# A change to a kernel

A Trainium2 kernel in Tile for eight cores. Each change is traced through the code before it is run; then its result is given, and at the end why.

## The inputs

From the reference program:

~~~python
kernel_name = 'mk_macaron_d2_jaxref_r8_523bbe'
~~~

The reference program's inputs, by name, type and shape, before any split over the cores:

~~~text
L0_attn_x: bfloat16 [2, 1024, 256]
L0_attn_w_qkv: bfloat16 [768, 256]
L0_attn_w_proj: bfloat16 [256, 256]
L0_ffn_w_fc: bfloat16 [640, 256]
L0_ffn_w_proj: bfloat16 [256, 640]
L1_attn_wq: bfloat16 [256, 256]
L1_attn_wk: bfloat16 [256, 64]
L1_attn_wv: bfloat16 [256, 64]
L1_attn_wo: bfloat16 [256, 256]
L1_ffn_w1: bfloat16 [1024, 256]
L1_ffn_b1: bfloat16 [1024]
L1_ffn_w2: bfloat16 [256, 1024]
L1_ffn_b2: bfloat16 [256]
~~~

## The kernel

This version passes the check below.

~~~python
import concourse.bass as bass
from concourse import mybir
F32 = mybir.dt.float32
BF = mybir.dt.bfloat16
I32 = mybir.dt.int32
ALU = mybir.AluOpType
ACT = mybir.ActivationFunctionType
AX = mybir.AxisListType
def input_shard_spec():
    return {}
def kernel(tc, ins, outs):
    nc = tc.nc
    out = outs[0]
    with (
        tc.sbuf_pool(name="const", bufs=1) as cpool,
        tc.sbuf_pool(name="work", bufs=2) as wpool,
        tc.psum_pool(name="psum", bufs=1) as pp,
    ):
        Kernel(tc, nc, ins, out, cpool, wpool, pp).run()
def steps(gens, order):
    for k in order.split():
        next(gens[k], None)
class Kernel:
    def __init__(self, tc, nc, ins, out, cpool, wpool, pp):
        self.tc, self.nc, self.ins, self.out = tc, nc, ins, out
        self.c, self.w, self.pp = cpool, wpool, pp
    def ct(self, shape, dt, name):
        return self.c.tile(shape, dt, name=name)
    def wt(self, shape, dt, name, bufs=2):
        return self.w.tile(shape, dt, name=name, tag=name, bufs=bufs)
    def big(self, shape, dt=F32):
        return self.pp.tile(shape, dt, name="big", tag="big", bufs=2)
    def st(self, shape, dt=F32):
        return self.pp.tile(shape, dt, name="st", tag="st", bufs=3)
    def pv(self, shape, dt=F32):
        return self.pp.tile(shape, dt, name="pv", tag="pv", bufs=1)
    def misc(self, shape, dt=F32):
        return self.st(shape, dt)
    def run(self):
        nc = self.nc
        E = mybir.EngineType
        self.loads()
        self.consts_a()
        xa, xb, x4 = {}, {}, {}
        yT = self.ct([128, 2, 16, 2, 8], BF, "yT")
        with self.tc.manual_schedule(engines={E.PE, E.DVE, E.Activation, E.Pool}):
            self.startup(xa)
            g = {
                "a": self.attn0(0, xa, yT), "b": self.attn0(1, xa, yT),
                "x": self.ffn0(self.x2[0], xb, 0, True), "y": self.ffn0(self.x2[1], xb, 1, True),
                "p": self.prep_ffn1(),
            }
            steps(g, "a b x y a b x y a b a b a b x y a b p a b x y a b a p b x y a b p a p b a b p a b")
            nc.scalar.activation(out=self.warm[:], in_=self.last_e, func=ACT.Gelu)
            g.update({"m": self.mid(0, yT, xb, x4), "n": self.mid(1, yT, xb, x4), "d": self.dummies()})
            steps(g, "p m n m n p m n p m n p m n p m n p m n d m n m n m n m n d m n m n m n m n m n")
            for k in g.values():
                for _ in k:
                    pass
            nc.scalar.activation(out=self.warm[:], in_=self.last_r, func=ACT.Exp)
        for t in range(2):
            self.exchange(t)
        with self.tc.manual_schedule(engines={E.PE}):
            self.attn1(x4)
    def mid(self, t, yT, xb, x4):
        x2 = yield from self.l0_proj(t, yT, xb)
        r = {}
        yield from self.ffn0(x2, r, 0)
        x = yield from self.ffn1(r[0], f"x4_{t}")
        x4[t] = x
        self.x4done.append(t)
        yield from self.kv_send(t, x)
    def dummies(self):
        while len(self.x4done) < 2:
            ps = self.pv([128, 512])
            for _ in range(6):
                self.nc.tensor.matmul(ps[:], lhsT=self.ident[:], rhs=self.w1T[:, 0, 0:512], start=True, stop=True)
            yield 0
    def startup(self, xa):
        nc = self.nc
        self.x4done = []
        self.consts_b()
        self.alloc_l1()
        s1 = self.abs_sum(self.wfc, "fc", False)
        s2 = self.abs_sum(self.wpr, "pr", False)
        self.wfcT = self.ct([128, 2, 640], BF, "wfcT")
        self.wprT = self.ct([128, 5, 256], BF, "wprT")
        self.wqkvT = self.ct([128, 2, 768], BF, "wqkvT")
        self.wqrep = self.ct([128, 2, 16, 8, 16], BF, "wqrep")
        am1, thr1 = self.thresholds(s1, 640 * 256, 1e-5, 0.7, "fc")
        self.ternary(self.wfc[:].rearrange("p a b -> p (a b)"), thr1)
        am2, thr2 = self.thresholds(s2, 640 * 256, 1e-5, 0.7, "pr")
        f = [self.ffn0(self.x1[t], xa, t) for t in range(2)]
        next(f[0])
        next(f[1])
        self.ternary(self.wpr[:].rearrange("p a b -> p (a b)"), thr2)
        for kt in range(2):
            self.transpose_kt(self.wfc, self.wfcT, [kt], self.st([128, 1, 640], BF))
        self.c0 = self.ct([128, 1], F32, "c0")
        nc.vector.tensor_scalar(out=self.c0[:], in0=am1[:], scalar1=am1[:, 0:1], scalar2=0.5, op0=ALU.mult, op1=ALU.mult)
        nc.vector.tensor_scalar(out=self.c0[:], in0=self.c0[:], scalar1=am2[:, 0:1], scalar2=None, op0=ALU.mult)
        next(f[0])
        next(f[1])
        next(f[0])
        self.transpose_kt(self.wpr, self.wprT, [0, 1, 2], self.st([128, 3, 256], BF))
        self.transpose_kt(self.wpr, self.wprT, [3, 4], self.pv([128, 2, 256], BF))
        next(f[1])
        next(f[0])
        for kt in range(2):
            self.transpose_kt(self.wqkv, self.wqkvT, [kt], self.st([128, 1, 768], BF))
        next(f[0])
        next(f[1])
        next(f[1])
        for kt in range(2):
            nc.vector.tensor_copy(
                out=self.wqrep[:, kt],
                in_=self.wqkvT[:, kt, 0:256].rearrange("p (i d) -> p i d", d=16).unsqueeze(2).broadcast_to([128, 16, 8, 16]),
            )
        self.prep_l1attn()
    def loads(self):
        nc = self.nc
        ins = {k: (a[:, :, :] if len(a.shape) == 3 else a[:, :] if len(a.shape) == 2 else a[:]) for k, a in self.ins.items()}
        x = ins["L0_attn_x"]
        def load(eng, name, key, shape, n=None):
            t = self.ct(shape, BF, name)
            src = ins[key] if n is None else ins[key].rearrange("(n p) d -> p n d", p=128)
            eng.dma_start(out=t[:], in_=src)
            return t
        sy, sc, g = nc.sync, nc.scalar, nc.gpsimd
        self.wfc = load(sy, "wfc", "L0_ffn_w_fc", [128, 5, 256], 5)
        self.wpr = load(sc, "wpr", "L0_ffn_w_proj", [128, 2, 640], 2)
        self.warm = self.ct([128, 1], F32, "warm")
        nc.vector.memset(self.warm[:], 0.0)
        nc.scalar.activation(out=self.warm[:], in_=self.warm[:], func=ACT.Exp)
        pid = sy.partition_id()
        b, cc = pid // 4, pid % 4
        xf = x.flatten_outer_dims()
        x1 = self.ct([128, 2, 256], BF, "x1")
        sy.dma_start(out=x1[:], in_=xf[bass.ds(pid * 256, 256), :].rearrange("(t p) d -> p t d", p=128))
        self.wqkv = load(sy, "wqkv", "L0_attn_w_qkv", [128, 6, 256], 6)
        xv = x.rearrange("b (i c t) d -> b c i t d", c=4, t=16)
        x2 = self.ct([128, 2, 256], BF, "x2")
        for t in range(2):
            src = xv[bass.ds(b, 1), bass.ds(cc, 1), t * 8 : (t + 1) * 8]
            sy.dma_start(out=x2[:, t, :], in_=src[0, 0])
        self.x1 = [x1[:, t, :] for t in range(2)]
        self.x2 = [x2[:, t, :] for t in range(2)]
        self.w1 = load(sy, "w1", "L1_ffn_w1", [128, 8, 256], 8)
        self.w2 = load(sy, "w2", "L1_ffn_w2", [128, 2, 1024], 2)
        self.wp0 = load(sy, "wp0", "L0_attn_w_proj", [128, 2, 256], 2)
        self.b1 = self.ct([128, 1024], BF, "b1")
        self.b2 = self.ct([128, 256], BF, "b2")
        nc.vector.memset(self.b1[:], 0.0)
        nc.vector.memset(self.b2[:], 0.0)
        sy.dma_start(out=self.b1[0:1, :], in_=ins["L1_ffn_b1"].unsqueeze(0))
        sy.dma_start(out=self.b2[0:1, :], in_=ins["L1_ffn_b2"].unsqueeze(0))
        self.wq = load(sy, "wq", "L1_attn_wq", [128, 2, 256], 2)
        self.wk = load(sy, "wk", "L1_attn_wk", [128, 2, 64], 2)
        self.wv = load(sy, "wv", "L1_attn_wv", [128, 2, 64], 2)
        self.wo = self.ct([64, 4, 256], BF, "wo")
        wov = ins["L1_attn_wo"].rearrange("(j h d) e -> h j d e", h=4, d=8)
        for h in range(4):
            sy.dma_start(out=self.wo[:, h, :], in_=wov[h])
    def iota(self, name, shape, pat, base=0, cm=0, dt=F32):
        return self._iota(name, shape, pat, base, cm, dt)
    def eq(self, name, shape, pat, col, dt=BF):
        r = self.iota(name + "_r", shape, pat)
        o = self.ct(shape, dt, name)
        self.nc.vector.tensor_scalar(out=o[:], in0=r[:], scalar1=col[:, 0:1], scalar2=None, op0=ALU.is_equal)
        return o
    def eqp(self, name, shape, pat, col, dt=BF):
        r = self.iota(name + "_r", shape, pat)
        o = self.ct(shape, dt, name)
        self.nc.gpsimd.tensor_scalar(out=o[:], in0=r[:], scalar1=col[:, 0:1], scalar2=None, op0=ALU.is_equal)
        return o
    def consts_a(self):
        v, g = self.nc.vector, self.nc.gpsimd
        self.pf = self.iota("pf", [128, 1], [[0, 1]], 0, 1)
        self.ident = self.eq("ident", [128, 128], [[1, 128]], self.pf)
        self.onesf = self.ct([128, 128], F32, "onesf")
        g.memset(self.onesf[:], 1.0)
        self.nhalf = self.ct([128, 1], F32, "nhalf")
        g.memset(self.nhalf[:], -0.5)
        pi = self.iota("pi", [128, 1], [[0, 1]], 0, 1, I32)
        def icol(name, s1, op0, s2=None, op1=None):
            a = self.ct([128, 1], I32, name + "_i")
            if op1 is None:
                v.tensor_scalar(out=a[:], in0=pi[:], scalar1=s1, scalar2=None, op0=op0)
            else:
                v.tensor_scalar(out=a[:], in0=pi[:], scalar1=s1, scalar2=s2, op0=op0, op1=op1)
            f = self.ct([128, 1], F32, name)
            v.tensor_copy(out=f[:], in_=a[:])
            return f
        self.ic = {}
        self.ic['p15'] = icol("p15", 15, ALU.bitwise_and)
        self.ic['pd16'] = icol("pd16", 4, ALU.logical_shift_right)
        self.ic['p31'] = icol("p31", 31, ALU.bitwise_and)
        self.ic['p24'] = icol("p24", 24, ALU.bitwise_and)
        self.ic['p16s'] = icol("p16s", 16, ALU.bitwise_and, 2, ALU.logical_shift_left)
    def consts_b(self):
        nc = self.nc
        v = g = nc.gpsimd
        p15 = self.ic['p15']
        pd16 = self.ic['pd16']
        self.maskA = self.eqp("maskA", [128, 256], [[1, 16], [0, 16]], p15)
        self.maskU = self.eqp("maskU", [128, 128], [[1, 8], [0, 16]], pd16)
        self.onesblk = self.eqp("onesblk", [128, 8], [[1, 8]], pd16)
        self.maskAf = self.eqp("maskAf", [128, 16], [[1, 16]], p15, F32)
        self.maskUf = self.eqp("maskUf", [128, 8], [[1, 8]], pd16, F32)
        self.p15 = p15
        p31 = self.ic['p31']
        p24 = self.ic['p24']
        p16s = self.ic['p16s']
        tq = self.ct([128, 1], F32, "tq")
        v.tensor_tensor(out=tq[:], in0=p15[:], in1=p16s[:], op=ALU.add)
        self.iq = self.eqp("iq", [128, 128], [[0, 4], [1, 32]], p31)
        def colmask(name, val):
            o = self.ct([128, 1], F32, name)
            v.tensor_scalar(out=o[:], in0=p24[:], scalar1=float(val), scalar2=None, op0=ALU.is_equal)
            return o
        self.mlK, self.mlQ, self.onesK = colmask("mlK", 8), colmask("mlQ", 16), colmask("onesK", 24)
        self.tq = tq
        self.wr = self.iota("wr", [128, 224], [[16, 7], [64, 2], [1, 16]], -48)
        self.ones1 = self.ct([128, 128], BF, "ones1")
        g.memset(self.ones1[:], 1.0)
    def consts_c(self):
        v = self.nc.vector
        pidv = v.partition_id()
        cc = pidv % 4
        self.negm = self.ct([128, 128], BF, "negm")
        v.tensor_scalar(out=self.negm[:], in0=self.wr[:, bass.ds(96 - cc * 32, 128)], scalar1=self.tq[:, 0:1], scalar2=-1e30, op0=ALU.is_gt, op1=ALU.mult)
        self.slot = (pidv // 4) * 4
    def _iota(self, name, shape, pat, base, cm, dt):
        t = self.ct(shape, dt, name)
        kw = {} if dt == I32 else {"allow_small_or_imprecise_dtypes": True}
        self.nc.gpsimd.iota(t[:], pattern=pat, base=base, channel_multiplier=cm, **kw)
        return t
    def abs_sum(self, w, name, on_act):
        nc = self.nc
        flat = w[:].rearrange("p a b -> p (a b)")
        tot = flat.shape[1]
        if not on_act:
            s = self.ct([128, 2], F32, name + "_s")
            hf = tot // 2
            nc.vector.tensor_reduce(out=s[:, 0:1], in_=flat[:, 0:hf], axis=AX.X, op=ALU.add, apply_absolute_value=True)
            junk = self.wt([128, 640], BF, "junk", 1)
            nc.scalar.activation(out=junk[:, :hf], in_=flat[:, hf:], func=ACT.Abs, accum_out=s[:, 1:2])
            return s
        nch = -(-tot // 640)
        step = tot // nch
        s = self.ct([128, nch], F32, name + "_sc")
        for i in range(nch):
            junk = self.wt([128, 640], BF, "junk", 1)
            nc.scalar.activation(out=junk[:, :step], in_=flat[:, i * step : (i + 1) * step], func=ACT.Abs, accum_out=s[:, i : i + 1])
        return s
    def thresholds(self, s, n, eps, k, name):
        nc = self.nc
        ps = self.st([128, 1])
        nch = s.shape[1]
        for i in range(nch):
            nc.tensor.matmul(ps[:], lhsT=self.onesf[:], rhs=s[:, i : i + 1], start=i == 0, stop=i == nch - 1)
        am = self.ct([128, 1], F32, name + "_am")
        nc.vector.tensor_scalar(out=am[:], in0=ps[:], scalar1=1.0 / n, scalar2=eps, op0=ALU.mult, op1=ALU.max)
        thr = self.ct([128, 2], F32, name + "_thr")
        nc.vector.tensor_scalar(out=thr[:, 0:1], in0=am[:], scalar1=k, scalar2=None, op0=ALU.mult)
        nc.vector.tensor_scalar(out=thr[:, 1:2], in0=am[:], scalar1=-k, scalar2=None, op0=ALU.mult)
        return am, thr
    def ternary(self, w, thr, on_pool=False):
        nc = self.nc
        n = w.shape[1]
        a = self.wt([128, 1280], BF, "tern_a", 2)
        b = self.wt([128, 1280], BF, "tern_b", 2)
        nc.vector.tensor_scalar(out=a[:, :n], in0=w, scalar1=thr[:, 0:1], scalar2=None, op0=ALU.is_gt)
        nc.vector.tensor_scalar(out=b[:, :n], in0=w, scalar1=thr[:, 1:2], scalar2=None, op0=ALU.is_lt)
        (nc.gpsimd if on_pool else nc.vector).tensor_tensor(out=w, in0=a[:, :n], in1=b[:, :n], op=ALU.subtract)
    def transpose_kt(self, w, o, kts, ps):
        nc = self.nc
        A = w.shape[1]
        for k, kt in enumerate(kts):
            for a in range(A):
                nc.tensor.transpose(ps[:, k, a * 128 : (a + 1) * 128], w[:, a, kt * 128 : (kt + 1) * 128], self.ident[:])
        nc.scalar.copy(out=o[:, kts[0] : kts[-1] + 1, :], in_=ps[:])
    def prep_ffn1(self):
        self.wp0T = self.ct([128, 2, 256], BF, "wp0T")
        self.w1T = self.ct([128, 2, 1024], BF, "w1T")
        self.w2T = self.ct([128, 8, 256], BF, "w2T")
        w1f, w2f = self.w1[:].rearrange("p a b -> p (a b)"), self.w2[:].rearrange("p a b -> p (a b)")
        s1 = self.abs_sum(self.w1, "w1", True)
        yield 0
        self.transpose_kt(self.wp0, self.wp0T, [0, 1], self.pv([128, 2, 256], BF))
        am1, thr1 = self.thresholds(s1, 1024 * 256, 1e-8, 0.5, "w1")
        yield 0
        for i in range(2):
            self.ternary(w1f[:, i * 1024 : (i + 1) * 1024], thr1, True)
        yield 0
        s2 = self.abs_sum(self.w2, "w2", True)
        yield 0
        am2, thr2 = self.thresholds(s2, 1024 * 256, 1e-8, 0.5, "w2")
        for i in range(2):
            self.ternary(w2f[:, i * 1024 : (i + 1) * 1024], thr2, True)
        yield 0
        for kt in range(2):
            self.transpose_kt(self.w1, self.w1T, [kt], self.pv([128, 1, 1024], BF))
            yield 0
        for q in range(2):
            self.transpose_kt(self.w2, self.w2T, [4 * q + k for k in range(4)], self.pv([128, 4, 256], BF))
            yield 0
    def prep_l1attn(self):
        nc = self.nc
        self.consts_c()
        for kt in range(2):
            for grp in range(2):
                src = self.wq[:, kt, grp * 128 : (grp + 1) * 128].rearrange("p (j h d) -> p h j d", j=4, h=4)
                srk = self.wk[:, kt, grp * 32 : (grp + 1) * 32].rearrange("p (j d) -> p j d", j=4)
                for rep in range(3):
                    nc.gpsimd.tensor_copy(out=self.wqA[:, kt, grp, :, :, rep * 8 : rep * 8 + 8], in_=src)
                    nc.gpsimd.tensor_copy(out=self.wkA[:, kt, grp, :, rep * 8 : rep * 8 + 8], in_=srk)
        nc.gpsimd.tensor_copy(out=self.wvP[:], in_=self.wv[:].rearrange("p k (j d) -> p k d j", d=8))
    def alloc_l1(self):
        g = self.nc.gpsimd
        self.wqA = self.ct([128, 2, 2, 4, 4, 32], BF, "wqA")
        self.wkA = self.ct([128, 2, 2, 4, 32], BF, "wkA")
        g.memset(self.wqA[:], 0.0)
        g.memset(self.wkA[:], 0.0)
        self.wvP = self.ct([128, 2, 8, 8], BF, "wvP")
        self.KT = self.ct([128, 2, 8, 128], BF, "KT")
        self.V = self.ct([128, 8, 8, 32], BF, "V")
        g.memset(self.V[:], 0.0)
        g.memset(self.V[:, :, :, 8:9], 1.0)
        self.Qt = [self.ct([128, 2, 512], BF, f"Qt{t}") for t in range(2)]
        self.KV = [self.ct([128, 3, 128], BF, f"KV{t}") for t in range(2)]
        self.KVall = [self.ct([128, 8, 384], BF, f"KVall{t}") for t in range(2)]
        self.Mst = [self.ct([128, 4, 128], BF, f"Mst{i}") for i in range(4)]
        for m in self.Mst:
            g.memset(m[:], 0.0)
        for t in range(2):
            g.memset(self.KV[t][64:128, 2, :], 0.0)
    def stats(self, x):
        nc = self.nc
        st = self.wt([128, 6], F32, "bnst", 6)
        nc.vector.bn_stats(out=st[:], in_=x)
        mv = self.wt([128, 2], F32, "bnmv", 6)
        nc.vector.bn_aggr(out=mv[:], in_=st[:])
        return mv
    def rstd(self, mv, name="rs"):
        nc = self.nc
        rs = self.wt([128, 1], F32, name, 4)
        ve = self.wt([128, 1], F32, name + "_v", 4)
        nc.vector.tensor_scalar(out=ve[:], in0=mv[:, 1:2], scalar1=1e-5, scalar2=None, op0=ALU.add)
        nc.gpsimd.tensor_tensor(out=rs[:], in0=ve[:], in1=self.nhalf[:], op=ALU.pow)
        return rs
    def tr2(self, xn, copy=None):
        nc = self.nc
        ps = self.st([128, 2, 128], BF)
        for kt in range(2):
            nc.tensor.transpose(ps[:, kt, :], xn[:, kt * 128 : (kt + 1) * 128], self.ident[:])
        xnT = self.wt([128, 2, 128], BF, "xnT", 4)
        (copy or nc.vector.tensor_copy)(out=xnT[:], in_=ps[:])
        return xnT
    def ln(self, x):
        nc = self.nc
        mv = self.stats(x)
        rs = self.rstd(mv)
        xn = self.wt([128, 256], BF, "xn", 4)
        nc.vector.tensor_scalar(out=xn[:], in0=x, scalar1=mv[:, 0:1], scalar2=rs[:, 0:1], op0=ALU.subtract, op1=ALU.mult)
        return xn
    def center(self, x):
        mv = self.stats(x)
        xn = self.wt([128, 256], BF, "xn", 4)
        self.nc.vector.tensor_scalar(out=xn[:], in0=x, scalar1=mv[:, 0:1], scalar2=None, op0=ALU.subtract)
        return xn, mv
    def inv_var(self, mv, scale):
        nc = self.nc
        r2 = self.wt([128, 1], F32, "r2", 6)
        nc.vector.tensor_scalar(out=r2[:], in0=mv[:, 1:2], scalar1=1e-5, scalar2=None, op0=ALU.add)
        nc.vector.reciprocal(out=r2[:], in_=r2[:])
        nc.vector.tensor_scalar(out=r2[:], in0=r2[:], scalar1=scale, scalar2=None, op0=ALU.mult)
        return r2
    def ffn0(self, x, res, key, side=False):
        nc = self.nc
        xn, mv = self.center(x)
        yield 0
        xnT = self.tr2(xn, nc.scalar.copy if side else None)
        yield 0
        h = self.big([128, 5, 128])
        for n in range(5):
            for kt in range(2):
                nc.tensor.matmul(h[:, n, :], lhsT=self.wfcT[:, kt, n * 128 : (n + 1) * 128], rhs=xnT[:, kt, :], start=kt == 0, stop=kt == 1)
        r = self.wt([128, 5, 128], BF, "ffr")
        nc.scalar.activation(out=r[:], in_=h[:], func=ACT.Relu)
        yield 0
        r2 = self.wt([128, 5, 128], BF, "ffr2")
        if side:
            nc.scalar.activation(out=r2[:], in_=r[:], func=ACT.Square)
        else:
            nc.vector.tensor_tensor(out=r2[:], in0=r[:], in1=r[:], op=ALU.mult)
        sc = self.inv_var(mv, self.c0[:, 0:1])
        yield 0
        y = self.st([128, 256])
        for n in range(5):
            nc.tensor.matmul(y[:], lhsT=r2[:, n, :], rhs=self.wprT[:, n, :], start=n == 0, stop=n == 4)
        xo = self.wt([128, 256], F32, "xres", 6)
        nc.vector.scalar_tensor_tensor(out=xo[:], in0=y[:], scalar=sc[:, 0:1], in1=x, op0=ALU.mult, op1=ALU.add)
        res[key] = xo[:]
        yield 0
    def ffn1(self, x, name):
        xn = self.ln(x)
        h = self.ffn1_bias()
        yield 0
        xnT = self.tr2(xn)
        yield 0
        return (yield from self.ffn1_core(x, xnT, h, name, F32, 0))
    def ffn1_bias(self):
        h = self.big([128, 8, 128])
        for n in range(8):
            self.nc.tensor.matmul(h[:, n, :], lhsT=self.b1[:, n * 128 : (n + 1) * 128], rhs=self.ones1[:], start=n % 4 == 0, stop=False, skip_group_check=True)
        return h
    def ffn1_core(self, x, xnT, h, name, odt, gap):
        nc = self.nc
        r = self.wt([128, 8, 128], BF, "f1r")
        for hf in range(2):
            for n in range(hf * 4, hf * 4 + 4):
                for kt in range(2):
                    nc.tensor.matmul(h[:, n, :], lhsT=self.w1T[:, kt, n * 128 : (n + 1) * 128], rhs=xnT[:, kt, :], start=False, stop=kt == 1, skip_group_check=True)
            nc.scalar.activation(out=r[:, hf * 4 : hf * 4 + 4, :], in_=h[:, hf * 4 : hf * 4 + 4, :], func=ACT.Gelu)
            self.last_r = r[:, 7, 0:1]
            yield gap
        y = self.st([128, 256])
        nc.tensor.matmul(y[:], lhsT=self.ones1[:], rhs=self.b2[:], start=True, stop=False)
        for n in range(8):
            nc.tensor.matmul(y[:], lhsT=r[:, n, :], rhs=self.w2T[:, n, :], start=False, stop=n == 7)
        xo = self.ct([128, 256], odt, name)
        nc.vector.scalar_tensor_tensor(out=xo[:], in0=y[:], scalar=0.5, in1=x, op0=ALU.mult, op1=ALU.add)
        yield gap
        return xo[:]
    def attn0(self, t, xa, yT):
        nc = self.nc
        xn, mv = self.center(xa[t])
        yield 0
        xnT = self.tr2(xn)
        yield 0
        W = self.wqkvT
        kv = self.st([128, 512])
        kps, vps = kv[:, 0:256].rearrange("p (a b) -> p a b", a=2), kv[:, 256:512]
        for jt in range(2):
            for kt in range(2):
                nc.tensor.matmul(kps[:, jt, :], lhsT=W[:, kt, 256 + jt * 128 : 256 + (jt + 1) * 128], rhs=xnT[:, kt, :], start=kt == 0, stop=kt == 1)
        for kt in range(2):
            nc.tensor.matmul(vps, lhsT=xnT[:, kt, :], rhs=W[:, kt, 512:768], start=kt == 0, stop=kt == 1)
        KTt = self.wt([128, 2, 128], BF, "a0k")
        nc.scalar.copy(out=KTt[:], in_=kps)
        Vt = self.wt([128, 16, 16], BF, "a0v")
        nc.scalar.copy(out=Vt[:].rearrange("p a b -> p (a b)"), in_=vps)
        yield 0
        Vx = self.wt([128, 16, 16, 16], BF, "a0vx")
        mA = self.maskA[:].rearrange("p (a d) -> p a d", a=16)
        def vx(eng, a0, a1):
            eng.tensor_tensor(
                out=Vx[:, :, a0:a1, :],
                in0=Vt[:].unsqueeze(2).broadcast_to([128, 16, a1 - a0, 16]),
                in1=mA[:, a0:a1, :].unsqueeze(1).broadcast_to([128, 16, a1 - a0, 16]), op=ALU.mult,
            )
        Q = self.wt([128, 16, 128], BF, "a0q")
        for half in range(2):
            qps = self.big([128, 8, 128])
            for i8 in range(8):
                i = half * 8 + i8
                for kt in range(2):
                    lhs = self.wqrep[:, kt, i].rearrange("p j d -> p (j d)")
                    nc.tensor.matmul(qps[:, i8, :], lhsT=lhs, rhs=xnT[:, kt, :], start=kt == 0, stop=kt == 1)
            nc.scalar.copy(out=Q[:, half * 8 : (half + 1) * 8, :], in_=qps[:])
            vx(*((nc.gpsimd, 8, 13) if half == 0 else (nc.vector, 0, 4)))
            yield 0
        sps = self.st([128, 16, 16])
        for half in range(2):
            for jt in range(2):
                pr = self.wt([128, 8, 128], BF, "a0p", 4)
                nc.vector.tensor_tensor(
                    out=pr[:],
                    in0=Q[:, half * 8 : (half + 1) * 8, :],
                    in1=KTt[:, jt, :].unsqueeze(1).broadcast_to([128, 8, 128]),
                    op=ALU.mult,
                )
                for i8 in range(8):
                    nc.tensor.matmul(sps[:, half * 8 + i8, jt * 8 : (jt + 1) * 8], lhsT=pr[:, i8, :], rhs=self.onesblk[:], start=True, stop=True)
            yield 0
            if half == 0:
                for a in range(13, 16):
                    nc.scalar.activation(out=Vx[:, :, a, :], in_=Vt[:], func=ACT.Copy, scale=self.maskAf[:, a : a + 1])
                rs = self.rstd(mv, "rs0")
                r2q = self.inv_var(mv, 0.25)
                yield 0
        vx(nc.vector, 4, 8)
        m = self.wt([128, 16], F32, "a0m")
        nc.vector.tensor_reduce(out=m[:], in_=sps[:], axis=AX.X, op=ALU.max)
        s = self.wt([128, 16, 16], F32, "a0s")
        nc.vector.tensor_tensor(out=s[:], in0=sps[:], in1=m[:].unsqueeze(2).broadcast_to([128, 16, 16]), op=ALU.subtract)
        yield 0
        e = self.wt([128, 16, 16], F32, "a0e")
        nc.scalar.activation(out=e[:], in_=s[:], func=ACT.Exp, scale=r2q[:, 0:1])
        self.last_e = e[:, 0, 0:1]
        yield 0
        l = self.wt([128, 16], F32, "a0l")
        nc.vector.tensor_reduce(out=l[:], in_=e[:], axis=AX.X, op=ALU.add)
        nc.vector.reciprocal(out=l[:], in_=l[:])
        nc.vector.tensor_scalar(out=l[:], in0=l[:], scalar1=rs[:, 0:1], scalar2=None, op0=ALU.mult)
        P = self.wt([128, 16, 16], BF, "a0P")
        nc.vector.tensor_tensor(out=P[:].rearrange("p j i -> p i j"), in0=e[:], in1=l[:].unsqueeze(2).broadcast_to([128, 16, 16]), op=ALU.mult)
        R = self.wt([128, 16, 8, 16], BF, "a0R")
        for u in (6, 7):
            nc.scalar.activation(out=R[:, :, u, :], in_=P[:], func=ACT.Copy, scale=self.maskUf[:, u : u + 1])
        nc.vector.tensor_tensor(
            out=R[:, :, 0:6, :],
            in0=P[:].unsqueeze(2).broadcast_to([128, 16, 6, 16]),
            in1=self.maskU[:].rearrange("p (u i) -> p u i", u=8)[:, 0:6].unsqueeze(1).broadcast_to([128, 16, 6, 16]),
            op=ALU.mult,
        )
        yield 0
        ops = self.st([128, 2, 8, 16])
        for half in range(2):
            for j in range(16):
                nc.tensor.matmul(
                    ops[:, half].rearrange("p u i -> p (u i)"),
                    lhsT=Vx[:, j, half * 8 : (half + 1) * 8, :].rearrange("p a d -> p (a d)"),
                    rhs=R[:, j].rearrange("p u i -> p (u i)"),
                    start=j == 0,
                    stop=j == 15,
                )
        for half in range(2):
            nc.scalar.copy(out=yT[:, half, :, t, :], in_=ops[:, half].rearrange("p u i -> p i u"))
        yield 0
    def l0_proj(self, t, yT, xb):
        nc = self.nc
        z = self.st([128, 256])
        for half in range(2):
            nc.tensor.matmul(
                z[:],
                lhsT=yT[:, half, t * 8 : (t + 1) * 8].rearrange("p i a b -> p (i a b)"),
                rhs=self.wp0T[:, half, :],
                start=half == 0,
                stop=half == 1,
            )
        xo = self.wt([128, 256], F32, "xres", 6)
        nc.vector.tensor_tensor(out=xo[:], in0=z[:], in1=xb[t], op=ALU.add)
        yield 0
        return xo[:]
    def kv_send(self, t, x):
        nc, tc = self.nc, self.tc
        xn = self.ln(x)
        yield 0
        xnT = self.tr2(xn)
        yield 0
        kps = self.st([128, 3, 128])
        for grp in range(2):
            for kt in range(2):
                nc.tensor.matmul(kps[:, grp, :], lhsT=self.wkA[:, kt, grp].rearrange("p j r -> p (j r)"), rhs=xnT[:, kt, :], start=kt == 0, stop=kt == 1)
        for kt in range(2):
            nc.tensor.matmul(kps[0:64, 2, :], lhsT=self.wvP[:, kt].rearrange("p d j -> p (d j)"), rhs=xnT[:, kt, :], start=kt == 0, stop=kt == 1)
        KV = self.KV[t]
        ak = self.wt([128, 2, 128], BF, "ak")
        nc.scalar.activation(out=ak[:], in_=kps[:, 0:2, :], func=ACT.Copy, scale=self.mlK[:, 0:1])
        nc.vector.scalar_tensor_tensor(out=KV[:, 0:2, :], in0=kps[:, 0:2, :], scalar=self.onesK[:, 0:1], in1=ak[:], op0=ALU.add, op1=ALU.subtract)
        nc.scalar.copy(out=KV[0:64, 2, :], in_=kps[0:64, 2, :])
        yield 0
        for grp in range(2):
            qps = self.st([128, 4, 128])
            for h in range(4):
                for kt in range(2):
                    nc.tensor.matmul(qps[:, h, :], lhsT=self.wqA[:, kt, grp, h].rearrange("p j r -> p (j r)"), rhs=xnT[:, kt, :], start=kt == 0, stop=kt == 1)
            aq = self.wt([128, 4, 128], BF, "aq")
            nc.scalar.activation(out=aq[:], in_=qps[:], func=ACT.Copy, scale=self.mlQ[:, 0:1])
            nc.vector.tensor_tensor(
                out=self.Qt[t][:, grp].rearrange("p (g h q) -> p h g q", g=4, h=4),
                in0=qps[:].rearrange("p h (g q) -> p h g q", g=4),
                in1=aq[:].rearrange("p h (g q) -> p h g q", g=4),
                op=ALU.subtract,
            )
            yield 0
    def exchange(self, t):
        tc = self.tc
        ev, KV = self.KVall[t], self.KV[t]
        mine = KV[:].rearrange("p a b -> p (a b)")
        with tc.collective(replica_groups=[list(range(8))], shared_outs=[ev[:]], sems=1) as cc:
            (recv,) = cc.sems
            inc = cc.remote_dma_broadcast_einops(ev[:], mine, remote_sem=recv, repeat="R p f -> S p R f")
            cc.wait_inc(recv, inc, acquire=[ev[:]])
    def kv_recv(self, t):
        nc = self.nc
        ev = self.KVall[t]
        for s in range(2):
            nc.vector.tensor_copy(
                out=self.KT[:, s, t * 4 : (t + 1) * 4, :].rearrange("p g (c q) -> p g c q", c=4),
                in_=ev[:, bass.ds(self.slot, 4), s * 128 : (s + 1) * 128].rearrange("p c (g q) -> p g c q", g=4),
            )
        VT = self.wt([64, 4, 128], BF, "VT")
        nc.vector.tensor_copy(
            out=VT[:].rearrange("p g (c q) -> p g c q", c=4),
            in_=ev[0:64, bass.ds(self.slot, 4), 256:384].rearrange("p c (g q) -> p g c q", g=4),
        )
        return VT
    def v_tr(self, t, VT):
        nc = self.nc
        vps = self.st([128, 4, 64], BF)
        for g in range(4):
            nc.tensor.transpose(vps[:, g, :], VT[:, g, :], self.ident[0:64, 0:64])
        nc.vector.tensor_copy(
            out=self.V[:, t * 4 : (t + 1) * 4, :, 0:8],
            in_=vps[:].rearrange("p g (d j) -> p g j d", j=8),
        )
    def s_items(self, t, grp, gs):
        nc = self.nc
        KT, Qt, Mst = self.KT[:, grp], self.Qt[t][:, grp], self.Mst[2 * t + grp]
        g0 = 4 * t
        items = []
        def mm(S, g, j, lo, hi):
            r = slice(32 * j, 32 * j + 32)
            last = 128 * (g0 + g + 1)
            diag = hi == last
            nc.tensor.matmul(S[:, 0 : hi - lo], lhsT=Qt[r, g * 128 : (g + 1) * 128], rhs=KT[r].rearrange("p a b -> p (a b)")[:, lo:hi], start=True, stop=not diag)
            return diag
        def mm_mask(S, j, n):
            r = slice(32 * j, 32 * j + 32)
            nc.tensor.matmul(S[:, n - 128 : n], lhsT=self.iq[r, :], rhs=self.negm[r, :], start=False, stop=True)
        def mcols(g):
            return Mst[:, g, :].rearrange("p (j r) -> p j r", r=32)[:, :, 24]
        def tile(g, js, lo, hi, dst):
            def fn():
                n = hi - lo
                S = self.big([128, 2, 512])
                order = [0, 1]
                ds = [mm(S[:, k], g, js[k], lo, hi) for k in order]
                for k, d in zip(order, ds):
                    if d:
                        mm_mask(S[:, k], js[k], n)
                nc.vector.tensor_reduce(out=dst, in_=S[:, :, 0:n], axis=AX.X, op=ALU.max, negate=True)
            items.append((len(js) * (hi - lo) * 1.04e-3 + 0.07, fn))
        if t == 0:
            for g in gs:
                n = 128 * (g + 1)
                for jp in range(2):
                    tile(g, [2 * jp, 2 * jp + 1], 0, n, mcols(g)[:, 2 * jp : 2 * jp + 2])
        else:
            for g in gs:
                mt = self.wt([128, 2, 4], F32, "mt", 4)
                n = 128 * (g0 + g + 1)
                for ch, (lo, hi) in enumerate(((0, 512), (512, n))):
                    for jp in range(2):
                        tile(g, [2 * jp, 2 * jp + 1], lo, hi, mt[:, ch, 2 * jp : 2 * jp + 2])
                c, f = items[-1]
                def comb(f=f, mt=mt, g=g):
                    f()
                    nc.vector.tensor_tensor(out=mcols(g), in0=mt[:, 0, :], in1=mt[:, 1, :], op=ALU.min)
                items[-1] = (c + 0.07, comb)
        return items
    def q_item(self, t, grp, gs):
        nc = self.nc
        Mst, Qt = self.Mst[2 * t + grp], self.Qt[t][:, grp]
        n, c0 = 128 * len(gs), 128 * gs[0]
        mps = self.st([128, n])
        nc.tensor.matmul(mps[:], lhsT=self.ident[:], rhs=Qt[:, c0 : c0 + n], start=True, stop=False)
        for k, g in enumerate(gs):
            nc.tensor.matmul(mps[:, k * 128 : (k + 1) * 128], lhsT=Mst[:, g, :], rhs=self.ident[:], start=False, stop=k == len(gs) - 1)
        Qa = self.wt([128, 256], BF, "Qa", 4)
        nc.scalar.copy(out=Qa[:, 0:n], in_=mps[:])
        return Qa
    def e_quads(self, t, grp, gs):
        kbs = list(range(4 * t + gs[-1] + 1))
        w = 4 // len(gs)
        return [kbs[i : i + w] for i in range(0, len(kbs), w)]
    def e_item(self, t, grp, gs, pack, j, Qa):
        nc = self.nc
        KT = self.KT[:, grp]
        g0 = 4 * t
        r = slice(32 * j, 32 * j + 32)
        S = self.st([128, 512])
        off, spans = 0, []
        for kb in pack:
            k0 = min(k for k, g in enumerate(gs) if g0 + g >= kb)
            c0 = 128 * k0
            n = 128 * len(gs) - c0
            diag = kb == g0 + gs[k0]
            nc.tensor.matmul(S[:, off : off + n], lhsT=KT[r, kb, :], rhs=Qa[r, c0 : c0 + n], start=True, stop=not diag)
            if diag:
                nc.tensor.matmul(S[:, off : off + 128], lhsT=self.negm[r, :], rhs=self.iq[r, :], start=False, stop=True)
            spans.append((kb, c0, off, n))
            off += n
        P = self.wt([128, 512], BF, "P", 14)
        nc.scalar.activation(out=P[:, 0:off], in_=S[:, 0:off], func=ACT.Exp, scale=8.0 ** -0.5)
        return P, spans
    def pv_quad(self, YL, grp, gs, Ps, first, last):
        nc = self.nc
        nsp = len(Ps[0][1])
        for k in range(nsp):
            for j in range(4):
                P, spans = Ps[j]
                kb, c0, off, n = spans[k]
                nc.tensor.matmul(
                    YL[32 * j : 32 * j + 32, gs[0] * 128 + c0 : gs[0] * 128 + c0 + n],
                    lhsT=self.V[:, kb, grp * 4 + j, :], rhs=P[:, off : off + n],
                    start=first and k == 0, stop=last and k == nsp - 1, skip_group_check=True,
                )
    def attn1(self, x):
        nc = self.nc
        phases = [(0, grp, gs) for grp in range(2) for gs in ((0, 1), (2, 3))]
        phases += [(1, 0, (g,)) for g in range(4)] + [(1, 1, (g,)) for g in (3, 2, 1, 0)]
        left = {(t, grp): sum(p[:2] == (t, grp) for p in phases) for t in range(2) for grp in range(2)}
        S = []
        Qas = {}
        VTs = {}
        def qfn(p):
            def fn():
                Qas[p] = self.q_item(*p)
            return fn
        def kvfn(t):
            def fn():
                VTs[t] = self.kv_recv(t)
            return fn
        for i, p in enumerate(phases):
            if i in (0, 4):
                S.append((0.0, kvfn(p[0])))
            its = self.s_items(*p)
            for k, (c, f) in enumerate(its):
                S.append((c, f))
                if k == min(1, len(its) - 1) and i in (0, 4):
                    S.append((0.0, lambda t=p[0]: self.v_tr(t, VTs[t])))
                if k == min(2, len(its) - 1) and i > 0:
                    S.append((0.0, qfn(phases[i - 1])))
        S.append((0.0, qfn(phases[-1])))
        E = []
        for i, p in enumerate(phases):
            packs = self.e_quads(*p)
            for k, pk in enumerate(packs):
                for j in range(4):
                    E.append((p, pk, j, k == 0, k == len(packs) - 1))
        delayed, held = [], []
        cnt = 0
        tS = tE = 0.0
        si = ei = 0
        quad = []
        YL = {}
        yn = {}
        def pv(p, Ps, firstq, lastq):
            t, grp, gs = p
            key = (t, grp)
            first = key not in YL
            if first:
                YL[key] = self.pv([128, 512])
            self.pv_quad(YL[key], grp, gs, Ps, first, lastq)
            left[key] -= lastq
            if left[key] == 0:
                ys = self.wt([128, 512], BF, "ys", 2)
                nc.scalar.copy(out=ys[:], in_=YL[key][:])
                delayed.append((cnt + 4, lambda: norm(key, ys)))
        def norm(key, ys):
            t, grp = key
            yq = self.st([128, 4, 4, 32], BF)
            for g in range(4):
                nc.tensor.transpose(yq[:, g].rearrange("p j r -> p (j r)"), ys[:, g * 128 : (g + 1) * 128], self.ident[:])
            rl = self.wt([128, 4, 4], F32, "rl", 2)
            nc.vector.reciprocal(out=rl[:], in_=yq[:, :, :, 8])
            if grp == 0:
                yn[t] = self.wt([128, 4, 2, 32], BF, "yn", 2)
            nc.vector.tensor_tensor(
                out=yn[t][:, :, grp, :].rearrange("p g (j d) -> p g j d", d=8),
                in0=yq[:, :, :, 0:8], in1=rl[:].unsqueeze(3).broadcast_to([128, 4, 4, 8]), op=ALU.mult,
            )
            if grp == 1:
                steps = self.finish_steps(t, x[t], yn[t])
                delayed.append((cnt + 4, lambda: runstep(steps)))
        def runstep(steps):
            n = next(steps, None)
            if n == "last":
                held.append(steps)
            elif n is not None:
                delayed.append((cnt + n, lambda: runstep(steps)))
        def pump(force=False):
            while True:
                due = [d for d in delayed if force or d[0] <= cnt]
                if not due:
                    return
                d = due[0]
                delayed.remove(d)
                d[1]()
        while si < len(S) or ei < len(E):
            p = E[ei][0] if ei < len(E) else None
            ready = p is not None and p in Qas
            if ready and (tE <= tS or si >= len(S)):
                p, pk, j, fq, lq = E[ei]
                ei += 1
                P, spans = self.e_item(p[0], p[1], p[2], pk, j, Qas[p])
                tE += sum(sp[3] for sp in spans) * 0.833e-3 + 0.06
                quad.append((P, spans))
                if j == 3:
                    delayed.append((cnt + 7, lambda p=p, q=quad, fq=fq, lq=lq: pv(p, q, fq, lq)))
                    quad = []
            else:
                c, f = S[si]
                si += 1
                f()
                tS += c
                if not ready:
                    tE = max(tE, tS)
            cnt += 1
            pump()
        for st in held:
            runstep(st)
        held = None
        while delayed:
            pump(True)
    def finish_steps(self, t, x, Y):
        nc = self.nc
        yps = self.st([64, 4, 128], BF)
        for g in range(4):
            nc.tensor.transpose(yps[:, g, :], Y[:, g].rearrange("p a b -> p (a b)"), self.ident[:])
        yt = self.wt([64, 4, 4, 32], BF, "yt")
        nc.vector.tensor_copy(out=yt[:].rearrange("p h g q -> p g h q"), in_=yps[:].rearrange("p g (h q) -> p g h q", h=4))
        yield 3
        z = self.st([128, 256])
        for h in range(4):
            nc.tensor.matmul(z[:], lhsT=yt[:, h].rearrange("p g q -> p (g q)"), rhs=self.wo[:, h, :], start=h == 0, stop=h == 3)
        xo = self.ct([128, 256], F32, f"x5_{t}")
        nc.vector.tensor_tensor(out=xo[:], in0=z[:], in1=x, op=ALU.add)
        x = xo[:]
        xn = self.ln(x)
        yield 5
        xnT = self.tr2(xn)
        if t == 0:
            yield "last"
        h = self.ffn1_bias()
        out = yield from self.ffn1_core(x, xnT, h, f"x6_{t}", BF, 3)
        self.emit_out(t, out)
    def emit_out(self, t, x):
        nc, tc = self.nc, self.tc
        evt = self.wt([128, 16, 16, 16], BF, "a0vx")
        ev = evt[:, 0:8].rearrange("p r a d -> p r (a d)")
        with tc.collective(replica_groups=[list(range(8))], shared_outs=[ev], sems=1) as cc:
            (recv,) = cc.sems
            inc = cc.remote_dma_broadcast_einops(ev, x, remote_sem=recv, repeat="R p f -> S p R f")
            cc.wait_inc(recv, inc, acquire=[ev])
        ov = self.out[:, :, :].rearrange("b (i c t) d -> b c i t d", c=4, t=16)
        engs = [nc.sync, nc.scalar]
        for r in range(8):
            dst = ov[r // 4, r % 4, t * 8 : (t + 1) * 8]
            engs[r % 2].dma_start(out=dst, in_=ev[:, r, :])
~~~

## The check

Each version is built for the chip and then run in the instruction-level simulator with its race detector on. The run must end, and the outputs must be finite and agree with the reference within bounds. A version can fail by a data race, a semaphore race, a deadlock, NaN or inf, wrong values, a read of memory that it has not written, or a refusal by the build. The simulator fills memory that was never written with NaN and refuses most reads of bytes that still belong to an earlier tile. Tile gives a tile its slot at its first write; tiles of one tag take their slots in the order in which the code first writes them, while other ready work may be reordered; a deadlock over slots is found when the kernel is built.

## Change 1, to the kernel above

~~~diff
--- before.py
+++ after.py
@@ -40,20 +40,19 @@
         nc = self.nc
         E = mybir.EngineType
         self.loads()
-        self.consts_a()
         xa, xb, x4 = {}, {}, {}
         yT = self.ct([128, 2, 16, 2, 8], BF, "yT")
         with self.tc.manual_schedule(engines={E.PE, E.DVE, E.Activation, E.Pool}):
-            self.startup(xa)
             g = {
-                "a": self.attn0(0, xa, yT), "b": self.attn0(1, xa, yT),
                 "x": self.ffn0(self.x2[0], xb, 0, True), "y": self.ffn0(self.x2[1], xb, 1, True),
                 "p": self.prep_ffn1(),
             }
-            steps(g, "a b x y a b x y a b a b a b x y a b p a b x y a b a p b x y a b p a p b a b p a b")
+            self.startup(xa, g)
+            g.update({"a": self.attn0(0, xa, yT), "b": self.attn0(1, xa, yT), "d": self.dummies()})
+            steps(g, "a b a b a b x y a b a b x y a b a b p a b x y a b a b x y a b a b a b a b d d a b x y p p")
             nc.scalar.activation(out=self.warm[:], in_=self.last_e, func=ACT.Gelu)
-            g.update({"m": self.mid(0, yT, xb, x4), "n": self.mid(1, yT, xb, x4), "d": self.dummies()})
-            steps(g, "p m n m n p m n p m n p m n p m n p m n d m n m n m n m n d m n m n m n m n m n")
+            g.update({"m": self.mid(0, yT, xb, x4), "n": self.mid(1, yT, xb, x4)})
+            steps(g, "m n m n m n m n p p m n d p p m n d m n p p m n m n m n m n m n d m n m n m n m n m n m n")
             for k in g.values():
                 for _ in k:
                     pass
@@ -72,50 +71,59 @@
         yield from self.kv_send(t, x)
     def dummies(self):
         while len(self.x4done) < 2:
+            src = self.wqkvT
             ps = self.pv([128, 512])
             for _ in range(6):
-                self.nc.tensor.matmul(ps[:], lhsT=self.ident[:], rhs=self.w1T[:, 0, 0:512], start=True, stop=True)
+                self.nc.tensor.matmul(ps[:], lhsT=self.ident[:], rhs=src[:, 0, 0:512], start=True, stop=True)
             yield 0
-    def startup(self, xa):
+    def startup(self, xa, g):
         nc = self.nc
         self.x4done = []
+        self.consts_a()
+        s1 = self.abs_sum(self.wfc, "fc", False)
+        s2 = self.abs_sum(self.wpr, "pr", False)
         self.consts_b()
         self.alloc_l1()
-        s1 = self.abs_sum(self.wfc, "fc", False)
-        s2 = self.abs_sum(self.wpr, "pr", False)
         self.wfcT = self.ct([128, 2, 640], BF, "wfcT")
         self.wprT = self.ct([128, 5, 256], BF, "wprT")
         self.wqkvT = self.ct([128, 2, 768], BF, "wqkvT")
         self.wqrep = self.ct([128, 2, 16, 8, 16], BF, "wqrep")
+        f = [self.ffn0(self.x1[t], xa, t) for t in range(2)]
         am1, thr1 = self.thresholds(s1, 640 * 256, 1e-5, 0.7, "fc")
         self.ternary(self.wfc[:].rearrange("p a b -> p (a b)"), thr1)
+        next(g["p"])
+        steps({"f": f[0], "h": f[1]}, "f h f h f h")
         am2, thr2 = self.thresholds(s2, 640 * 256, 1e-5, 0.7, "pr")
-        f = [self.ffn0(self.x1[t], xa, t) for t in range(2)]
+        tern_pr = self.ternary_steps(self.wpr[:].rearrange("p a b -> p (a b)"), thr2)
+        next(tern_pr)
+        for kt in range(2):
+            self.transpose_kt(self.wfc, self.wfcT, [kt], self.st([128, 1, 640], BF))
         next(f[0])
         next(f[1])
-        self.ternary(self.wpr[:].rearrange("p a b -> p (a b)"), thr2)
-        for kt in range(2):
-            self.transpose_kt(self.wfc, self.wfcT, [kt], self.st([128, 1, 640], BF))
+        for _ in tern_pr:
+            pass
         self.c0 = self.ct([128, 1], F32, "c0")
         nc.vector.tensor_scalar(out=self.c0[:], in0=am1[:], scalar1=am1[:, 0:1], scalar2=0.5, op0=ALU.mult, op1=ALU.mult)
         nc.vector.tensor_scalar(out=self.c0[:], in0=self.c0[:], scalar1=am2[:, 0:1], scalar2=None, op0=ALU.mult)
         next(f[0])
-        next(f[1])
-        next(f[0])
         self.transpose_kt(self.wpr, self.wprT, [0, 1, 2], self.st([128, 3, 256], BF))
         self.transpose_kt(self.wpr, self.wprT, [3, 4], self.pv([128, 2, 256], BF))
         next(f[1])
+        steps(g, "x y x y x y")
         next(f[0])
         for kt in range(2):
             self.transpose_kt(self.wqkv, self.wqkvT, [kt], self.st([128, 1, 768], BF))
+        next(f[1])
         next(f[0])
-        next(f[1])
         next(f[1])
         for kt in range(2):
             nc.vector.tensor_copy(
                 out=self.wqrep[:, kt],
                 in_=self.wqkvT[:, kt, 0:256].rearrange("p (i d) -> p i d", d=16).unsqueeze(2).broadcast_to([128, 16, 8, 16]),
             )
+        next(f[0])
+        next(f[1])
+        next(g["p"])
         self.prep_l1attn()
     def loads(self):
         nc = self.nc
@@ -255,10 +263,9 @@
         return s
     def thresholds(self, s, n, eps, k, name):
         nc = self.nc
+        nc.vector.tensor_reduce(out=s[:, 0:1], in_=s[:], axis=AX.X, op=ALU.add)
         ps = self.st([128, 1])
-        nch = s.shape[1]
-        for i in range(nch):
-            nc.tensor.matmul(ps[:], lhsT=self.onesf[:], rhs=s[:, i : i + 1], start=i == 0, stop=i == nch - 1)
+        nc.tensor.matmul(ps[:], lhsT=self.onesf[:], rhs=s[:, 0:1], start=True, stop=True)
         am = self.ct([128, 1], F32, name + "_am")
         nc.vector.tensor_scalar(out=am[:], in0=ps[:], scalar1=1.0 / n, scalar2=eps, op0=ALU.mult, op1=ALU.max)
         thr = self.ct([128, 2], F32, name + "_thr")
@@ -266,11 +273,15 @@
         nc.vector.tensor_scalar(out=thr[:, 1:2], in0=am[:], scalar1=-k, scalar2=None, op0=ALU.mult)
         return am, thr
     def ternary(self, w, thr, on_pool=False):
+        for _ in self.ternary_steps(w, thr, on_pool):
+            pass
+    def ternary_steps(self, w, thr, on_pool=False):
         nc = self.nc
         n = w.shape[1]
         a = self.wt([128, 1280], BF, "tern_a", 2)
         b = self.wt([128, 1280], BF, "tern_b", 2)
         nc.vector.tensor_scalar(out=a[:, :n], in0=w, scalar1=thr[:, 0:1], scalar2=None, op0=ALU.is_gt)
+        yield 0
         nc.vector.tensor_scalar(out=b[:, :n], in0=w, scalar1=thr[:, 1:2], scalar2=None, op0=ALU.is_lt)
         (nc.gpsimd if on_pool else nc.vector).tensor_tensor(out=w, in0=a[:, :n], in1=b[:, :n], op=ALU.subtract)
     def transpose_kt(self, w, o, kts, ps):
@@ -287,18 +298,20 @@
         w1f, w2f = self.w1[:].rearrange("p a b -> p (a b)"), self.w2[:].rearrange("p a b -> p (a b)")
         s1 = self.abs_sum(self.w1, "w1", True)
         yield 0
+        s2 = self.abs_sum(self.w2, "w2", True)
+        yield 0
+        am1, thr1 = self.thresholds(s1, 1024 * 256, 1e-8, 0.5, "w1")
+        am2, thr2 = self.thresholds(s2, 1024 * 256, 1e-8, 0.5, "w2")
+        yield 0
         self.transpose_kt(self.wp0, self.wp0T, [0, 1], self.pv([128, 2, 256], BF))
-        am1, thr1 = self.thresholds(s1, 1024 * 256, 1e-8, 0.5, "w1")
         yield 0
         for i in range(2):
             self.ternary(w1f[:, i * 1024 : (i + 1) * 1024], thr1, True)
-        yield 0
-        s2 = self.abs_sum(self.w2, "w2", True)
-        yield 0
-        am2, thr2 = self.thresholds(s2, 1024 * 256, 1e-8, 0.5, "w2")
+        self.prep_l1attn()
+        yield 0
         for i in range(2):
-            self.ternary(w2f[:, i * 1024 : (i + 1) * 1024], thr2, True)
-        yield 0
+            self.ternary(w2f[:, i * 1024 : (i + 1) * 1024], thr2)
+            yield 0
         for kt in range(2):
             self.transpose_kt(self.w1, self.w1T, [kt], self.pv([128, 1, 1024], BF))
             yield 0
@@ -359,13 +372,22 @@
         return xnT
     def ln(self, x):
         nc = self.nc
-        mv = self.stats(x)
+        mv = yield from self.stats_steps(x)
         rs = self.rstd(mv)
         xn = self.wt([128, 256], BF, "xn", 4)
         nc.vector.tensor_scalar(out=xn[:], in0=x, scalar1=mv[:, 0:1], scalar2=rs[:, 0:1], op0=ALU.subtract, op1=ALU.mult)
         return xn
+    def stats_steps(self, x):
+        nc = self.nc
+        st = self.wt([128, 6], F32, "bnst", 6)
+        nc.vector.bn_stats(out=st[:], in_=x)
+        yield 0
+        mv = self.wt([128, 2], F32, "bnmv", 6)
+        nc.vector.bn_aggr(out=mv[:], in_=st[:])
+        yield 0
+        return mv
     def center(self, x):
-        mv = self.stats(x)
+        mv = yield from self.stats_steps(x)
         xn = self.wt([128, 256], BF, "xn", 4)
         self.nc.vector.tensor_scalar(out=xn[:], in0=x, scalar1=mv[:, 0:1], scalar2=None, op0=ALU.subtract)
         return xn, mv
@@ -378,7 +400,7 @@
         return r2
     def ffn0(self, x, res, key, side=False):
         nc = self.nc
-        xn, mv = self.center(x)
+        xn, mv = yield from self.center(x)
         yield 0
         xnT = self.tr2(xn, nc.scalar.copy if side else None)
         yield 0
@@ -399,12 +421,13 @@
         y = self.st([128, 256])
         for n in range(5):
             nc.tensor.matmul(y[:], lhsT=r2[:, n, :], rhs=self.wprT[:, n, :], start=n == 0, stop=n == 4)
+        yield 0
         xo = self.wt([128, 256], F32, "xres", 6)
         nc.vector.scalar_tensor_tensor(out=xo[:], in0=y[:], scalar=sc[:, 0:1], in1=x, op0=ALU.mult, op1=ALU.add)
         res[key] = xo[:]
         yield 0
     def ffn1(self, x, name):
-        xn = self.ln(x)
+        xn = yield from self.ln(x)
         h = self.ffn1_bias()
         yield 0
         xnT = self.tr2(xn)
@@ -435,7 +458,7 @@
         return xo[:]
     def attn0(self, t, xa, yT):
         nc = self.nc
-        xn, mv = self.center(xa[t])
+        xn, mv = yield from self.center(xa[t])
         yield 0
         xnT = self.tr2(xn)
         yield 0
@@ -493,6 +516,7 @@
         vx(nc.vector, 4, 8)
         m = self.wt([128, 16], F32, "a0m")
         nc.vector.tensor_reduce(out=m[:], in_=sps[:], axis=AX.X, op=ALU.max)
+        yield 0
         s = self.wt([128, 16, 16], F32, "a0s")
         nc.vector.tensor_tensor(out=s[:], in0=sps[:], in1=m[:].unsqueeze(2).broadcast_to([128, 16, 16]), op=ALU.subtract)
         yield 0
@@ -502,10 +526,12 @@
         yield 0
         l = self.wt([128, 16], F32, "a0l")
         nc.vector.tensor_reduce(out=l[:], in_=e[:], axis=AX.X, op=ALU.add)
+        yield 0
         nc.vector.reciprocal(out=l[:], in_=l[:])
         nc.vector.tensor_scalar(out=l[:], in0=l[:], scalar1=rs[:, 0:1], scalar2=None, op0=ALU.mult)
         P = self.wt([128, 16, 16], BF, "a0P")
         nc.vector.tensor_tensor(out=P[:].rearrange("p j i -> p i j"), in0=e[:], in1=l[:].unsqueeze(2).broadcast_to([128, 16, 16]), op=ALU.mult)
+        yield 0
         R = self.wt([128, 16, 8, 16], BF, "a0R")
         for u in (6, 7):
             nc.scalar.activation(out=R[:, :, u, :], in_=P[:], func=ACT.Copy, scale=self.maskUf[:, u : u + 1])
@@ -546,7 +572,7 @@
         return xo[:]
     def kv_send(self, t, x):
         nc, tc = self.nc, self.tc
-        xn = self.ln(x)
+        xn = yield from self.ln(x)
         yield 0
         xnT = self.tr2(xn)
         yield 0
@@ -821,7 +847,7 @@
         xo = self.ct([128, 256], F32, f"x5_{t}")
         nc.vector.tensor_tensor(out=xo[:], in0=z[:], in1=x, op=ALU.add)
         x = xo[:]
-        xn = self.ln(x)
+        xn = yield from self.ln(x)
         yield 5
         xnT = self.tr2(xn)
         if t == 0:
~~~

### Trace

1. Diff, hunk by hunk.
 - `run`: `consts_a` moves into `startup`; `startup` takes `g`; generators `a`, `b`, `d` are made after it; both `steps` strings are rewritten.
 - `dummies`: the moving operand becomes `wqkvT`; tag `pv`.
 - `startup`: reordered; steps `f`, `h`, `x`, `y`, `p`; tags `st`, `pv`, `tern_a`, `tern_b`.
 - `thresholds`: a DVE reduce into `s[:, 0:1]`, then one matmul into `st`.
 - `ternary`: becomes a wrapper over a generator with one yield.
 - `prep_ffn1`: reordered; gains a call of `prep_l1attn`; the `w2` ternary goes to DVE.
 - `ln`, `center`: generators over `stats_steps`, two extra yields; tags `bnst`, `bnmv`.
 - `ffn0`: a yield between the `y` matmuls and `xo`; tag `st`.
 - `attn0`: yields after `m`, after the `l` reduce and after `P`.
 - `kv_send`, `ffn1`, `finish_steps`: `yield from self.ln(x)`.

2. Moved constants. `startup` calls `consts_a` first, so `ident`, `onesf`, `nhalf` and `ic` exist before `consts_b`, the transposes and `rstd`. `x4done` is set at the top of `startup`, and `dummies` runs later. Names are in order.

3. `thresholds`. For `w1`, 2048 columns give `nch` = 4 and step 512, so `s` is [128,4]; for `fc` and `pr` it is [128,2]. All columns are written by `abs_sum` before the reduce. Does the output, which overlaps the input's first element, spoil the sum? One result per partition is produced after the whole row is consumed, in fp32, SBUF to SBUF, on DVE. The matmul then reads `s[:, 0:1]`, with the dependency tracked by Tile. The value equals the former accumulated sum up to rounding.

4. `ffn0` resumptions. The yields are now: 1 `bn_stats`, 2 `bn_aggr`, 3 `xn`, 4 `tr2`, 5 `h` and `r`, 6 `r2` and `sc`, 7 `y` matmuls, 8 `xo`. In `startup`, `"f h f h f h"` gives 1 to 3; the pair after the `wfc` transposes gives 4, so `wfcT` is ready for 5. `c0` is made before 6. `wprT` is filled before 7. The two calls after the `wqrep` copies reach 8, so `xa[0]` and `xa[1]` are set. `"x y x y x y"` brings `x` and `y` to 3, and the first string of `run` holds five more of each, which is 8, so `xb` is set as well.

5. `prep_ffn1` resumptions. Eleven are needed: `s1`, `s2`, thresholds, `wp0T`, `w1` ternary, two for `w2`, two for `w1T`, two for `w2T`. `startup` gives 2, the first string gives `p`, `p p` (5 in all), the second gives three `p p` (11). `wp0T` comes at 4, before `m` starts.

6. Does calling `prep_l1attn` twice break anything? `consts_c` makes `negm` anew, under the same name in a pool with `bufs=1`. The first `negm` has only its own DVE write; `attn1` reads the second. The second write waits only for an earlier DVE instruction. `wqA`, `wkA` and `wvP` are rewritten with equal values before `kv_send`. Redundant work, no fault seen.

7. `attn0` resumptions, counted from the changed body:
 - 1 `bn_stats`, 2 `bn_aggr`, 3 `xn`, 4 `tr2`, 5 `KTt` and `Vt`;
 - 6 and 7 the two `Q` halves;
 - 8 first half of `sps`, 9 the `if half == 0` block, 10 second half;
 - 11 `m`, 12 `s`, 13 `e`, 14 `l` reduce, 15 `P`, 16 `R`, 17 `ops` and the copies into `yT`.
 Before the change there were 12 stages, and the old string held 13 `a`, so all of them ran.

8. The new string, counted: `a b a b a b` 3, `a b a b` 5, `a b a b` 7, `a b` after `p` 8, `a b a b` 10, `a b a b a b a b` 14, `a b` after `d d` 15. `startup` cannot step `a` or `b`, since `g.update({"a": ...` comes after it. So both stop after `P`, with `R` and `ops` not yet emitted.

9. PSUM slots in that string. Tag `st` has 3. At `a` 8 and `b` 8 two `sps` tiles go live. At `x` 7 and `y` 7, after `a` 10, two `y` tiles are asked for, which makes four. Does this deadlock? The fourth waits on PE for `sps` of `a`, whose last read is `nc.vector.tensor_tensor(out=s[:], in0=sps[:]...` at `a` 12. The DVE work up to there is `vx`, the `m` reduces and that subtract, all fed by PE work before the blocked matmul. Nothing on DVE waits for later PE work; `xo` comes only at `x` 8, after `a` 15. The slot frees.

10. Does anything finish `a` and `b` before `mid`? The second string starts `"m n m n m n m n p p m n d ..."` and has no `a` and no `b` at all. The only other stepping is `for k in g.values(): for _ in k: pass`, which stands after that `steps` call. So stages 16 and 17 are emitted after every listed `m` and `n`.

11. What does `m` read first? `mid` begins with `x2 = yield from self.l0_proj(t, yT, xb)`, and before its first yield `l0_proj` issues matmuls with `lhsT=yT[:, half, t * 8 : (t + 1) * 8]`. The writers of `yT` are only `nc.scalar.copy(out=yT[:, half, :, t, :], ...` in stage 17 of each `attn0`. `yT` comes from `ct` with no memset. For `t` = 0 the slice is `i` 0 to 7 over both tiles, so it needs both `a` and `b` to be finished; neither has written a byte.

12. Could Tile put the later copies ahead of these matmuls? A write that follows a read in the code is a write-after-read dependency, so the copies come after the reads; manual order on PE and Activation fixes the emission too. No data dependency points from the copies to the matmuls. The tile is read before its first write, at which it would receive its slot.

13. Remaining places. `dummies` reads `wqkvT`, filled in `startup`. `finish_steps` now yields 0 twice from `ln`; `runstep` appends `cnt + 0` and `pump` runs it at once. `tern_pr` finishes before the `wpr` transposes. `warm` reads `last_e`, set at 13. None is met before step 11.

14. Weighing. The read of `yT` before any write is certain on every schedule, since the count is 15 against 17 and no later string resumes `a` or `b` before `m`. Finite wrong values or NaN in the output would be consequences of that same read; a build complaint about a tile with no slot is a less likely form. The forecast is a failure by reading memory that was never written.

Verdict before the run: it reads memory that it has not written, or goes out of bounds (chance of passing: 3 in 100).

### Result

The version read memory that it had not written, or went out of bounds.

~~~text
concourse.bass_interp.WorkerFailure: Worker process crashed during simulation: 1 (exit code 1), 2 (exit code 1), 3 (exit code 1), 4 (exit code 1), 5 (exit code 1), 6 (exit code 1), 7 (exit code 1), 8 (exit code 1)
Worker 1 raised RuntimeError: Attempt to read data for sbuf tensor yT_142 (id: 21) accessed memory that's uninitialized
(The other workers' errors are in this exception's `raised`, and on stderr.)
~~~

## Trying a fix

Steps 8, 10 and 11 found it: the message's `yT_142` is the SBUF tile `yT`, read by `l0_proj` with `a` and `b` stopped at stage 15 of 17. Two more resumptions of each must precede the first `m`; no other generator is short.

~~~diff
--- before.py
+++ after.py
@@ -50,5 +50,5 @@
             self.startup(xa, g)
             g.update({"a": self.attn0(0, xa, yT), "b": self.attn0(1, xa, yT), "d": self.dummies()})
-            steps(g, "a b a b a b x y a b a b x y a b a b p a b x y a b a b x y a b a b a b a b d d a b x y p p")
+            steps(g, "a b a b a b x y a b a b x y a b a b p a b x y a b a b x y a b a b a b a b d d a b x y p p a b a b")
             nc.scalar.activation(out=self.warm[:], in_=self.last_e, func=ACT.Gelu)
             g.update({"m": self.mid(0, yT, xb, x4), "n": self.mid(1, yT, xb, x4)})
~~~

Each of `a` and `b` now gets 17 resumptions, so both have copied into `yT` before `m` starts. The new risk is tag `st`: by then `x` and `y` have read their `y` tiles, so the two `ops` tiles and the first `z` fit three slots, and the second `z` waits only for a ScalarE copy. The in-place reduce and the doubled `prep_l1attn` look harmless, but their values were never compared. Chance of passing: 85 in 100.

The patched version passed the check.

The run confirms that two more `a` and two more `b` suffice in the simulator; the patched version was not run on a chip. It cures the fault and gives up no part of the change: `l0_proj` needed these stages first anyway. The head of the second string would serve too. "no other generator is short" is false: `m` and `n` are listed 18 times for 23 stages, and the cleanup loop finishes them before `exchange`. "only for a ScalarE copy" should say two.

## Why change 1 failed

The deciding rule comes from the code: a generator emits only what its resumptions reach, and a write emitted later in program order cannot feed an earlier read. Before the change the first string ran `attn0` to its end, with one resumption to spare, so the copies stood ahead of `mid`. A chip would be harmed too: the projection would multiply whatever those SBUF bytes held (not run).

The trace in hindsight. Steps 7, 8, 10 and 11 together decided it, and they hold. Step 3's closing of the overlapping reduce rests on a guess about when its result is written; the patched version keeps that line and its values passed, which settles it for the simulator alone. Step 6 partly assumes how a repeated name in a pool with `bufs=1` is placed; the patched version keeps the double call and passes. Step 13's last sentence is false as written: `tern_pr`, the two `d` steps and the first `warm` activation all come before the first `m`. None of them is at fault, so the verdict stands. The result settles step 14's doubt: the program was built, and the simulator refused the read.

To carry over. When yields are added to a generator that a hand-written schedule steps, recount its resumptions against its new stages, and check that the stage writing a shared buffer is reached before the first stage that reads it; a cleanup loop that stands after that reading stage comes too late for the write.
